# A change to a kernel

A Trainium2 kernel in raw Bass. Each change is traced through the code before it is run; then its result is given, and at the end why.

## The inputs

From the reference program:

~~~python
kernel_name = 'mk_recurrent_d2_jaxref_r8_4446d7'
~~~

The reference program's inputs, by name, type and shape:

~~~text
L0_attn_x: float32 [32, 256, 128]
L0_attn_Wq1: float32 [128, 128]
L0_attn_Wk1: float32 [128, 128]
L0_attn_Wq2: float32 [128, 128]
L0_attn_Wk2: float32 [128, 128]
L0_attn_Wv: float32 [128, 128]
L0_attn_Wout: float32 [128, 128]
L0_ffn_gate_w: float32 [128, 8]
L0_ffn_bias: float32 [8]
L0_ffn_up_w: float32 [8, 128, 512]
L0_ffn_up_b: float32 [8, 512]
L0_ffn_down_w: float32 [8, 512, 128]
L0_ffn_down_b: float32 [8, 128]
L0_ffn_sw_up: float32 [128, 512]
L0_ffn_sb_up: float32 [512]
L0_ffn_sw_down: float32 [512, 128]
L0_ffn_sb_down: float32 [128]
L1_attn_q_w: float32 [128, 128]
L1_attn_k_w: float32 [128, 128]
L1_attn_v_w: float32 [128, 128]
L1_attn_o_w: float32 [128, 128]
L1_attn_o_b: float32 [128]
L1_attn_unity_scale: float32 []
L1_ffn_wg: float32 [128, 8]
L1_ffn_w1: float32 [8, 128, 512]
L1_ffn_b1: float32 [8, 512]
L1_ffn_w2: float32 [8, 512, 128]
L1_ffn_b2: float32 [8, 128]
~~~

## The kernel

This version passes the check below. Parts that the changes do not touch are left out, as marked.

~~~python
from contextlib import ExitStack
import concourse.bass as bass
from concourse import mybir
F32 = mybir.dt.float32
BF16 = mybir.dt.bfloat16
I32 = mybir.dt.int32
ALU = mybir.AluOpType
ACT = mybir.ActivationFunctionType
AX = mybir.AxisListType
P = 128
T = 8192
NT = T // P
NB = 32
E = 8
C = 128
HID = 512
SL = 256
NX0 = 2 * T // SL + E - 1
NX1 = 2 * T // SL
CAP = 2048
NEG = -1.0e30
NU = NB * 6
NG = NT // 4
KEPT = 18
NF = 3
# ... lines 26 to 33 stand in the diff
    v = ap.unsqueeze(axis)
    shape = list(v.shape)
    shape[axis] = n
    return v.to_broadcast(shape)
def route_step(u):
    if u < 0:
        return 7
    if u < 6:
        return 1
    return {10: 1, 11: 1, 16: 1, 22: 1, 28: 1}.get(u, 1 if 29 <= u < 60 else 0)
def scatter_steps():
    steps, n = {}, 0
    for u in range(35, NU):
        for _ in range((1, 1, 2, 1, 0, 0)[u % 6]):
            if n < 2 * NT:
                steps.setdefault(u, []).append((n // 2, n % 2))
                n += 1
    while n < 2 * NT:
        steps.setdefault(NU, []).append((n // 2, n % 2))
        n += 1
    return steps
def masked_before(u):
    return 4 * (u // 6) + (0, 1, 2, 2, 2, 3)[u % 6]
# ... lines 57 to 78 left out
        self.engine, self.sem, self.n = engine, sem, 0
# ... lines 80 to 82 left out
        return self.n
    def wait(self, n=None):
        self.engine.wait_ge(self.sem, self.n if n is None else n)
class Sems:
    pass
class Mem:
    pass
def memory(nc, ctx, a, out):
    m = Mem()
    def sbx(stack, name, shape, dt=F32):
        return stack.enter_context(nc.sbuf_tensor("s_" + name, shape, dt))
    def sb(name, shape, dt=F32):
        return sbx(ctx, name, shape, dt)
    m.a = a
    ps = m.ps = ctx.enter_context(nc.psum_tensor("ps", [P, 4096], F32))
    m.PS = [ps[:, 512 * k:512 * k + 512] for k in range(8)]
    m.PA = ps[:, 0:1024]
    m.PB = [ps[:, 1024 + 1024 * k:2048 + 1024 * k] for k in range(2)]
    m.xd0 = nc.dram_tensor("xd0", (NX0 * SL, C), F32, kind="Internal").ap()
    m.yd0 = nc.dram_tensor("yd0", (NX0 * SL, C), F32, kind="Internal").ap()
    m.xd1 = nc.dram_tensor("xd1", (NX1 * SL + 2 * T, C), F32, kind="Internal").ap()
    m.yd1 = nc.dram_tensor("yd1", (NX1 * SL, C), F32, kind="Internal").ap()
    m.x1d = nc.dram_tensor("x1d", (T, C), F32, kind="Internal").ap().rearrange("(i p) c -> p i c", p=P)
# ... lines 106 to 112 stand in the diff
    small = m.small = sb("small", [P, 160])
    m.slots = sb("slots", [P, 2, NT], I32)
    m.gslot = sb("gslot", [P, 2, NT], I32)
    m.wgt = sb("wgt", [P, 2, NT])
    m.LG = sb("LG", [P, NT, E])
    m.mv = sb("mv", [P, NT, 2])
    m.rstd = sb("rstd", [P, NT])
    m.pw = sb("pw", [P, 2])
    m.scl = sb("scl", [P, 2])
    m.wgA = sb("wgA", [P, 2, E])
    m.bias8 = sb("bias8", [P, E])
    m.w6 = [sb(f"w6{k}", [P, 8, 6]) for k in range(2)]
    m.tmp = [sb(f"tmp{k}", [P, 8]) for k in range(4)]
    m.kst = small[:, 0:8]
    m.iota256 = small[:, 8:72]
    m.tix = small[:, 72:144]
    m.pcol = small[:, 144:145]
    m.eoff = small[:, 146:154]
    m.mk = [small[:, 154 + j:155 + j] for j in range(4)]
    lg_words = m.LG[:].rearrange("p i e -> p (i e)")
    m.idxw, m.idxb = (lg_words[:, 72 * k:72 * k + 72].bitcast(I32) for k in range(2))
    m.UB = lg_words[:, 144:432].rearrange("p (i j) -> p i j", j=4)
    def routing(stack, nm, mem=None):
# ... lines 136 to 140 left out
        SA, TS = mem if mem else (sbx(stack, nm + x, [P, 2 * NT, E]) for x in ("SA", "TS"))
# ... lines 142 to 152 left out
    m.r0.sc = m.SC
# ... lines 154 to 169 left out
    x.X = [sbx(es, f"X0_{k}", [P, 2, C]) for k in range(6)]
# ... lines 171 to 186 left out
    es.close()
    rs_words = m.RS[:]
    taken = [0]
    def from_rs(shape, dt=F32):
        n = shape[0] * (shape[1] if len(shape) == 2 else 1)
        w = n if dt == F32 else n // 2
        v = rs_words[:, taken[0]:taken[0] + w]
        taken[0] += w
        if dt != F32:
            v = v.bitcast(dt)
        return v.rearrange("p (a b) -> p a b", a=shape[0]) if len(shape) == 2 else v
    m.W1 = from_rs([3, P])
    m.OW = from_rs([P])
    m.OB = from_rs([C])
    m.MQ = from_rs([2, P], BF16)
    m.AUG = from_rs([16, P], BF16)
    m.MVt = [from_rs([256], BF16) for k in range(2)]
    m.rs_constants = taken[0]
    m.MM = [from_rs([2, 16]) for k in range(2)]
    m.MR = from_rs([2, 16])
    m.MS = [from_rs([2, P], BF16) for k in range(2)]
    m.SS = from_rs([2 * KEPT, C])
    assert taken[0] <= NT * C
# ... lines 210 to 216 stand in the diff
    m.ON = sbx(bt, "ON", [P, 4, 32])
    m.PX = [sbx(bt, f"PX{k}", [P, 4, 512]) for k in range(2)]
    m.RC = sbx(bt, "RC", [P, 256])
    m.YC = sbx(bt, "YC", [P, 256])
    m.small1 = sbx(bt, "small1", [P, 2 * NT])
    m.mx = sbx(bt, "mx", [P, NT])
    m.r1 = routing(bt, "r1", [m.SS[:, 20 + 8 * k:28 + 8 * k, :].rearrange("p a (i e) -> p (a i) e", e=E) for k in range(2)])
    m.r1.sc = m.LG
    x = m.x1 = Mem()
    x.n, x.base, x.NWB, x.NXB = NX1, NX0, 2, 4
    x.W = [sbx(bt, f"W1_{k}", [P, 2, 512]) for k in range(2)]
    x.X = [sbx(bt, f"X1_{k}", [P, 2, C]) for k in range(4)]
    m.b1s, m.b2s = sbx(bt, "b1s", [P, E, 4]), sbx(bt, "b2s", [P, E, C])
    bt.close()
    xn_words = m.XN[:].rearrange("p i c -> p (i c)")
    def carver():
        used = [0]
        def carve(shape):
            n = 1
            for d in shape:
                n *= d
            v = xn_words[:, used[0]:used[0] + n]
            used[0] += n
# ... lines 240 to 254 left out
def semaphores(nc, ctx):
    s = Sems()
    def sem(name):
        return ctx.enter_context(nc.semaphore(name))
# ... lines 259 to 265 left out
    s.gate, s.gate_exp, s.onehot, s.cnt, s.cnt_sb, s.rank, s.total, s.total_sb, s.low, s.low_used, s.slots, s.idx, s.ub = (
        sem(n) for n in ("gate", "gate_exp", "onehot", "cnt", "cnt_sb", "rank", "total", "total_sb", "low", "low_used",
                         "slots", "idx", "ub"))
    s.zvm, s.proj, s.rt, s.rq, s.ka, s.qm, s.vproj, s.vm, s.sc1, s.ev1, s.mask, s.sc2, s.prod, s.pv, s.yt = (sem(n) for n in (
        "zvm", "proj", "rt", "rq", "ka", "qm", "vproj", "vm", "sc1", "ev1", "mask", "sc2", "prod", "pv", "yt"))
    s.turn, s.xg, s.eup, s.eact, s.edown, s.y = (sem(n) for n in ("turn", "xg", "eup", "eact", "edown", "y"))
    s.W = [[sem(f"l_W{n}_{k}") for k in range((5, 2)[n])] for n in range(2)]
    s.X = [[sem(f"l_X{n}_{k}") for k in range((6, 4)[n])] for n in range(2)]
# ... lines 274 to 280 left out
    s.zw, s.zv, s.xw, s.qp, s.kp, s.vp, s.qs, s.ks, s.vn, s.q4, s.k4 = (sem(n) for n in (
        "zw", "zv", "xw", "qp", "kp", "vp", "qs", "ks", "vn", "q4", "k4"))
    s.scl_a, s.scl, s.max, s.maxv, s.neg, s.mturn, s.mvt = (sem(n) for n in (
        "scl_a", "scl", "max", "maxv", "neg", "mturn", "mvt"))
    s.sc, s.ex, s.wv, s.rec, s.yn, s.o1, s.given = (sem(n) for n in ("sc", "ex", "wv", "rec", "yn", "o1", "given"))
# ... lines 286 to 304 left out
def expert_rows(e, m, s, x, n):
    X, Y = s.X[n], s.Y[n]
    def load(i):
        if i >= x.NXB:
            e.wait_ge(s.turn, x.base + i - x.NXB + 1)
        e.dma_start(x.X[i % x.NXB][:], x.xr[i]).then_inc(X[i % x.NXB], 16)
# ... lines 311 to 338 left out
def second_constants(e, m, s):
    a = m.a
    e.wait_ge(s.oproj, -(-m.rs_constants // 512))
    for d, src in ((m.W1, a["w1a"].rearrange("c (m n) -> c m n", m=3)), (m.OW, a["o_w"]),
# ... lines 343 to 345 left out
                   (m.MVt[0][0:64, :], a["c_mv"].bitcast(BF16)), (m.MVt[1][0:64, :], a["c_mv"].bitcast(BF16))):
        e.dma_start(d, src).then_inc(s.c1, 16)
# ... lines 348 to 395 left out
                e.wait_ge(s.out[p % NF], 16 * (p // NF))
            e.dma_start(m.ZX[p % NF], m.x1d[:, 4 * p:4 * p + 4, :]).then_inc(s.zx[p % NF], 16)
        p = final_pair(t, 2)
        if p is not None:
            e.wait_ge(s.fx, p + 1)
            e.dma_start(m.ov[:, 4 * p:4 * p + 4, :], m.ZX[p % NF]).then_inc(s.out[p % NF], 16)
        if t == MOE_AFTER:
            e.wait_ge(s.scat1, 16 * 2 * NT)
            expert_rows(e, m, s, m.x1, 1)
    for k in range(NF):
        e.wait_ge(s.out[k], 16 * len(range(k, NP, NF)))
def scatter_rows(e, m, xd, sem, i, k):
    e.indirect_dma_start(out=xd, out_offset=bass.IndirectOffsetOnAxis(ap=m.slots[:, k, i:i + 1], axis=0),
                         in_=m.XN[:, i, :], in_offset=None).then_inc(sem, 16)
def query_sum(e, m, s, b, x):
    q, rt = 2 * b + x // 2, m.RT[0]
    e.wait_ge(s.rt, 4 * b + x + 1)
    if q >= 2:
        e.wait_ge(s.qm, q - 1)
    e.tensor_tensor(m.RQ[q % 2][:], rt[:, 0:256], rt[:, 256:512], ALU.add).then_inc(s.rq, 1)
def causal(e, m, s, u):
    sel = m.S1[u % 3][:].rearrange("p (b q) -> p b q", q=P)
    e.wait_ge(s.ev1, u + 1)
# ... lines 419 to 452 stand in the diff
    for k in range(8):
        e.wait_ge(s.var, k + 1)
        e.tensor_tensor(m.rstd[:, 8 * k:8 * k + 8], m.tmp[k % 2][:, 0:8], half.to_broadcast([P, 8]), ALU.pow).then_inc(s.rstd, 1)
        if k == 4:
            query_sum(e, m, s, 0, 0)
        if k == 6:
            query_sum(e, m, s, 0, 2)
    query_sum(e, m, s, 1, 0)
    scatters = scatter_steps()
    for u in range(-1, NU):
        v, b = u % 6, u // 6
        if u >= 0 and v == 1 and b + 1 < NB:
            query_sum(e, m, s, b + 1, 2)
        if v == 5 and 0 <= b < NB - 2:
            query_sum(e, m, s, b + 2, 0)
        if u + 1 < NU and (u + 1) % 6 in (0, 1, 4, 5):
            causal(e, m, s, u + 1)
        for i, k in scatters.get(u, []):
            e.wait_ge(s.slots, 1)
            e.wait_ge(s.zero, 272)
            scatter_rows(e, m, m.xd0, s.scat0, i, k)
    for i, k in scatters.get(NU, []):
        scatter_rows(e, m, m.xd0, s.scat0, i, k)
# ... lines 476 to 491 left out
                        e.wait_ge(s.oproj, g - 2)
                    if g >= 6 and n == 7:
                        e.wait_ge(s.xpose, g + 11)
                    e.indirect_dma_start(out=m.YG[g % 3][:, c, k, :], out_offset=None, in_=m.yd0,
                                         in_offset=bass.IndirectOffsetOnAxis(ap=m.gslot[:, k, 4 * g + c:4 * g + c + 1], axis=0)
                                         ).then_inc(s.yg[g % 3], 16)
        if g >= 3:
            r = g - 3
            e.wait_ge(s.var, 9 + r)
            e.tensor_tensor(m.rstd[:, 4 * r:4 * r + 4], m.tmp[r % 4][:, 0:4], half.to_broadcast([P, 4]), ALU.pow).then_inc(s.rstd, 1)
    barrier(e, s, 5)
    for x in (m.XW[0][:], m.XW[1][:], m.XW[2][:], m.MS[0], m.MS[1]):
        e.memset(x, 0.0).then_inc(s.zw, 1)
    for b in range(3):
        windows(e, m, s, b)
    scatters = scatter_slots()
    for t in range(NB):
        p = final_pair(t, 0)
        rows = scatters.get(t, [])
        if p == 0:
            e.wait_ge(s.edown, NX0 + NX1)
            for k in range(2):
# ... lines 514 to 520 stand in the diff
                e.wait_ge(s.slots, 2)
                scatter_rows(e, m, m.xd1, s.scat1, *rows[sorted(at).index(n)])
            if p is not None and n in GATHER_AT:
                c, r = divmod(GATHER_AT.index(n), 2)
                if p >= NF and c + r == 0:
                    e.wait_ge(s.fcomb, p - NF + 1)
                e.indirect_dma_start(out=m.ZG[p % NF][:, c, r, :], out_offset=None, in_=m.yd1,
                                     in_offset=bass.IndirectOffsetOnAxis(ap=m.gslot[:, r, 4 * p + c:4 * p + c + 1], axis=0)
                                     ).then_inc(s.zg[p % NF], 16)
def route_consts(e, m, s, r):
    e.dma_start(r.low[:], m.a["c_low"]).then_inc(s.const, 16)
    e.dma_start(r.ones[:], m.a["c_ones"]).then_inc(s.const, 16)
def query_masks(e, m, s, b, kind, js):
    q = 2 * b + kind
    e.wait_ge(s.rq, q + 1)
    if b >= 2:
        e.wait_ge((s.sc1, s.sc2)[kind], 6 * (b - 1))
    for j in js:
        i = e.mul(m.QM[b % 2][:, kind, j, :], m.RQ[q % 2][:], m.mk[j])
        if j == 3:
            i.then_inc(s.qm, 1)
def value_copy(e, m, s, b):
# ... lines 543 to 549 stand in the diff
def first_scores_copy(e, m, s, u):
    e.wait_ge(s.sc1, u + 1)
    if u >= 3:
        e.wait_ge(s.prod, u - 2)
    e.mul(m.S1[u % 3][:], m.PA, 1.0 / 64.0).then_inc(s.ev1, 1)
def queries_copy(e, m, s, b):
    e.wait_ge(s.qp, b + 1)
    if b >= 2:
# ... lines 558 to 582 stand in the diff
    src = m.PS[7].rearrange("p (g h d) -> p g h d", g=16, h=4)
    e.wait_ge(s.vp, b + 1)
    e.wait_ge(s.zv, 2)
    if b >= 2:
        e.wait_ge(s.wv, 2 * (b - 1))
    e.copy(dst, src).then_inc(s.vn, 1)
def maximum_copy(e, m, s, b):
# ... lines 590 to 596 stand in the diff
        e.wait_ge(s.sc, 2 * n + half + 1)
        if b >= 1 and half == 0:
            e.wait_ge(s.wv, n - 1)
        e.activation(m.PX[hp][:, 2 * half:2 * half + 2, :].rearrange("p r n -> p (r n)"),
                     m.ps[:, (2 + 2 * half) * 512:(4 + 2 * half) * 512], ACT.Exp, scale=m.scl[:, 0:1]).then_inc(s.ex, 1)
def expert_act(e, m, s, x, n, func, bias):
    if n == 0:
        e.wait_ge(s.ub, 1)
    else:
        e.wait_ge(s.bb, 32)
    for i in range(x.n):
        for j in range(4):
            e.wait_ge(s.eup, 4 * (x.base + i) + j + 1)
            if x.base + i >= 2:
                e.wait_ge(s.edown, x.base + i - 1)
            e.activation(x.HH[i % 2][:, j, :], m.PS[j][:, 0:SL], func, bias=bias(i, j)).then_inc(s.eact, 1)
        if n == 1 and i % 8 == 4 and 16 <= i + 4 < x.n:
            second_weights(e, m, s, (i + 4) // 8)
def shared_act(e, m, s, g):
    if g >= 2:
        e.wait_ge(s.sdown, g - 1)
    for j in range(4):
        e.wait_ge(s.sup, 4 * g + j + 1)
        e.activation(m.H[g % 2][:, j, :], m.PS[(4 * g + j) % 3], ACT.Gelu, bias=m.sbu[:, j:j + 1]).then_inc(s.hact, 1)
def end_act(e, m, s, g, k):
# ... lines 622 to 628 left out
    if k == 1:
        e.wait_ge(s.xpose, 17 + g)
        e.copy(m.XT[:, g * 512:g * 512 + 512], m.PS[7][:]).then_inc(s.xt, 1)
    if k == 2:
        e.wait_ge(s.lg1, g + 1)
        e.copy(m.LG[:, 4 * g:4 * g + 4, :].rearrange("p c n -> p (c n)"), m.PS[7][:, 0:4 * E]).then_inc(s.lg_sb, 1)
def scalar_program(e, m, s):
    a = m.a
    for dst, src in ((m.ident[:], a["c_ident"]), (m.small[:], a["c_small"]), (m.wgA[:, 0, :], a["g0"]),
                     (m.wgA[:, 1, :], a["g1"]), (m.bias8[:], a["bias"].partition_broadcast(P)),
                     (m.scl[:], a["us"].partition_broadcast(P))):
        e.dma_start(dst, src).then_inc(s.const, 16)
    e.wait_ge(s.const, 96)
    e.copy(m.identb[:], m.ident[:])
    e.dma_start(m.upb[:], a["up_b"].rearrange("e (p j) -> p e j", j=4)).then_inc(s.upb, 16)
    route_consts(e, m, s, m.r0)
    for g in range(16):
        e.wait_ge(s.xpose, g + 1)
        e.copy(m.XT[:, g * 512:g * 512 + 512], m.PS[g % 2][:]).then_inc(s.xt, 1)
# ... lines 648 to 653 left out
    for u in range(-1, NU + 4):
# ... lines 655 to 667 left out
        if v == 2 and b >= 1:
            e.wait_ge(s.pv, 3 * b)
            e.copy(m.RS[:, (b - 1) * 256:b * 256], m.PS[6][:, 0:256]).then_inc(s.yt, 1)
    expert_act(e, m, s, m.x0, 0, ACT.Gelu, lambda i, j: m.UB[:, i, j:j + 1])
    e.wait_ge(s.sw, 80)
    shared_act(e, m, s, 0)
    for g in range(NG + 5):
        if 0 <= g - 5 < NG:
            end_act(e, m, s, g - 5, 1)
        if g + 1 < NG:
            shared_act(e, m, s, g + 1)
        if 0 <= g - 5 < NG:
            end_act(e, m, s, g - 5, 2)
        if 0 <= g - 1 < NG:
            end_act(e, m, s, g - 1, 0)
    barrier(e, s, 5)
    e.activation(m.scl[:, 1:2], m.scl[:, 0:1], ACT.Exp, scale=-1.0).then_inc(s.scl_a, 1)
    e.dma_start(m.small1[:], m.a["c_tok"]).then_inc(s.const, 16)
    route_consts(e, m, s, m.r1)
    queries_copy(e, m, s, 0)
    e.wait_ge(s.gate, 2)
    e.activation(m.LG[:], m.LG[:], ACT.Exp).then_inc(s.gate_exp, 1)
    keys_copy(e, m, s, 0)
    keys_apart(e, m, s, 0)
# ... lines 692 to 713 stand in the diff
            if p >= NF:
# ... lines 715 to 721 stand in the diff
    O, O2, SA, TS, pos, sf, base = r.O, r.O2, r.SA, r.TS, r.pos, r.sf, r.base
    c1, s2 = SA[:, 0:NT, :], SA[:, NT:2 * NT, :]
    flat = TS.rearrange("p i e -> p (i e)")
    mm = flat[:, 0:2 * NT].rearrange("p (k i) -> p k i", k=2)
    rr = flat[:, 2 * NT:3 * NT]
    k3 = bcast(m.kst, 1, NT)
    cur = r.sc[:]
    for k in range(2):
        o.wait()
        o.mark(e.tensor_reduce(mm[:, k, :], cur, AX.X, ALU.max))
        yield
        o.wait()
        o.mark(e.tensor_tensor(c1, cur, bcast(mm[:, k, :], 2, E), ALU.is_equal))
        yield
        o.wait()
        o.mark(e.tensor_tensor(c1, c1, k3, ALU.mult))
        yield
        o.wait()
        o.mark(e.tensor_reduce(rr, c1, AX.X, ALU.max))
        yield
        o.wait()
        if k == 0:
# ... lines 744 to 761 left out
    bank = m.PS[7]
    e.wait_ge(s.cnt, layer + 1)
    e.tensor_copy(r.cnt[:], bank[:, 0:E]).then_inc(s.cnt_sb, 1)
    yield
    e.wait_ge(s.cnt_sb, layer + 1)
# ... lines 767 to 769 left out
    ex, inc, cnt = TS, SA, base[:, 3, :]
# ... lines 771 to 776 left out
    for k in range(2):
        half = ex[:, k * NT:(k + 1) * NT, :]
        e.wait_ge(s.low, 2 * layer + k + 1)
        e.tensor_tensor(half, r.O[:, k, :, :], bank[:].rearrange("p (i e) -> p i e", e=E), ALU.mult).then_inc(s.low_used, 1)
        yield
    e.wait_ge(s.low_used, 2 * layer + 2)
    o.mark(e.tensor_reduce(pos[:], ex, AX.X, ALU.add))
    yield
    if layer == 0:
# ... lines 786 to 788 left out
        o.mark(e.tensor_reduce(base[:, 0, :], b64, AX.X, ALU.add))
# ... lines 790 to 803 left out
    o.mark(e.tensor_tensor(ex, O2, bcast(bs, 1, 2 * NT), ALU.mult))
    yield
    o.wait()
    o.mark(e.tensor_reduce(sf[:], ex, AX.X, ALU.add))
# ... lines 808 to 842 left out
def gate_first(e, m, s, o):
    sc, base = m.SC, m.r0.base
    e.wait_ge(s.logits, 1)
    e.wait_ge(s.const, 96)
    e.tensor_tensor(sc[:], m.PS[6][:].rearrange("p (i e) -> p i e", e=E), bcast(m.bias8[:], 1, NT), ALU.add).then_inc(s.gate, 1)
    e.wait_ge(s.gate_exp, 1)
    o.mark(e.tensor_scalar(sc[:], sc[:], 1.0, None, ALU.add))
    o.wait()
    o.mark(e.reciprocal(sc[:], sc[:]))
# ... lines 852 to 854 left out
    eid, oh, ixf = (sc[:].rearrange("p i e -> p (i e)")[:, 72 * q:72 * (q + 1)] for q in range(3))
    o.wait()
    o.mark(e.tensor_reduce(eid, m.big[:].rearrange("p e i -> p i e"), AX.X, ALU.add))
# ... lines 858 to 880 left out
def gate_second(e, m, s, o):
    mx, sc = m.mx, m.LG
    o.mark(e.tensor_reduce(mx[:], sc[:], AX.X, ALU.max))
    o.wait()
    e.tensor_tensor(sc[:], sc[:], bcast(mx[:], 2, E), ALU.subtract).then_inc(s.gate, 1)
# ... lines 886 to 888 left out
    o.mark(e.tensor_reduce(mx[:], sc[:], AX.X, ALU.add))
# ... lines 890 to 892 left out
    o.mark(e.tensor_tensor(sc[:], sc[:], bcast(mx[:], 2, E), ALU.mult))
    yield
    yield from route_dve(e, m, s, o, m.r1, 1)
def statistics(e, m, s, o, i0, n, src, w6, tmp):
    done = [o.mark(e.bn_stats(w6[:, k, :], src[:, k, :])) for k in range(n)]
# ... lines 898 to 903 left out
def normalise(e, m, s, i0, n, src):
    for k in range(n):
        i = e.tensor_scalar(m.XN[:, i0 + k, :], src[:, k, :], m.mv[:, i0 + k, 0:1], m.rstd[:, i0 + k:i0 + k + 1],
# ... lines 907 to 920 left out
def end_dve(e, m, s, o, g, k):
    U, YG, X, am = m.U[g % 2], m.YG[g % 3], m.XB[g % 5], m.am[g % 2]
    if k == 0:
# ... lines 924 to 937 left out
        o.mark(e.tensor_reduce(am[:, 0:4], U[:], AX.X, ALU.max, apply_absolute_value=True))
        o.wait()
        o.mark(e.tensor_scalar(am[:, 4:8], am[:, 0:4], 0.1, 1e-6, ALU.mult, ALU.add))
        o.wait()
        o.mark(e.reciprocal(am[:, 0:4], am[:, 4:8]))
        o.wait()
        e.tensor_scalar(am[:, 4:8], am[:, 0:4], 0.05, None, ALU.mult).then_inc(s.u, 1)
    if k == 1:
        e.wait_ge(s.tanh, g + 1)
        o.mark(e.scalar_tensor_tensor(U[:], m.EX[g % 2][:], 1.0, U[:], ALU.add, ALU.mult))
        o.wait()
        e.wait_ge(s.oproj, g + 1)
        for c in range(4):
            i = e.scalar_tensor_tensor(U[:, c, :], m.PS[(6, 3)[g % 2]][:, c * P:(c + 1) * P], am[:, 4 + c:5 + c], U[:, c, :],
                                       ALU.mult, ALU.mult)
        i.then_inc(s.p6, 1)
        e.wait_ge(s.p6, g + 1)
        e.wait_ge(s.xb[g % 5], 16 * (g // 5 + 1))
        e.tensor_tensor(X[:], U[:], X[:], ALU.add).then_inc(s.x1, 1)
        e.wait_ge(s.x1, g + 1)
        if g >= 4:
            e.wait_ge(s.rstd, 8 + g - 3)
        statistics(e, m, s, o, 4 * g, 4, X, m.w6[g % 2], m.tmp[g % 4])
# ... lines 961 to 973 stand in the diff
    e.wait_ge(s.maxv, 4 * b + 4)
    if b >= 2:
        e.wait_ge(s.mturn, b - 1)
    o.mark(e.tensor_copy(high, MM))
    o.wait()
    o.mark(e.tensor_tensor(MR, MM, high, ALU.subtract))
    o.wait()
    o.mark(e.tensor_copy(middle, MR))
    o.wait()
    e.tensor_tensor(low, MR, middle, ALU.subtract).then_inc(s.neg, 1)
def divide_second(e, m, s, b):
    e.wait_ge(s.wv, 2 * b + 2)
    e.reciprocal(m.RC[:], m.PS[6][:, 256:512]).then_inc(s.rec, 1)
    e.wait_ge(s.rec, b + 1)
    if b >= 1:
        e.wait_ge(s.o1, b)
    e.tensor_tensor(m.YC[:], m.PS[6][:, 0:256], m.RC[:], ALU.mult).then_inc(s.yn, 1)
def keep_second(e, m, s, b):
    at = 2 * (b % KEPT)
    e.wait_ge(s.o1, b + 1)
    if b >= KEPT:
        e.wait_ge(s.taken, (b - KEPT) // 2 + 1)
    e.tensor_tensor(m.SS[:, at:at + 2, :], m.PS[6][:, 0:256].rearrange("p (c n) -> p c n", c=2), bcast(m.OB, 1, 2),
                    ALU.add).then_inc(s.given, 1)
def combine_last(e, m, s, o, p):
    z = p % NF
    U, ZG = m.ZU[z], m.ZG[z]
# ... lines 1001 to 1010 left out
def gate_last(e, m, s, p):
    z, at = p % NF, 4 * (p % (KEPT // 2))
    U = m.ZU[z]
# ... lines 1014 to 1045 left out
def vector_program(e, m, s):
# ... lines 1047 to 1079 left out
            if v in (0, 2) and b + 1 < NB:
                rotate(e, m, s, b + 1, 2 + v // 2)
            if v in (4, 5) and b + 2 < NB:
                rotate(e, m, s, b + 2, v - 4)
    expert_dve(e, m, s, m.x0, 0, lambda i: m.DBt[i % 5][:])
    e.wait_ge(s.sw, 80)
    for g in range(NG + 3):
        if 0 <= g - 3 < NG:
            end_dve(e, m, s, o, g - 3, 2)
        if g < NG:
            end_dve(e, m, s, o, g, 0)
        if 0 <= g - 1 < NG:
            end_dve(e, m, s, o, g - 1, 1)
    barrier(e, s, 5)
    gate = gate_second(e, m, s, o)
    next(gate)
    for x in (m.VN[0], m.VN[1], m.ON):
        e.memset(x[:], 0.0).then_inc(s.zv, 1)
    e.wait_ge(s.zv, 3)
    e.memset(view(m.ON[:], 0, [[40, 4], [1, 8]]), 1.0).then_inc(s.zv, 1)
    e.wait_ge(s.scl_a, 1)
    o.mark(e.tensor_scalar(m.scl[:, 1:2], m.scl[:, 1:2], 1.0, None, ALU.add))
    o.wait()
# ... lines 1103 to 1113 stand in the diff
        if t + 1 < NB:
# ... lines 1115 to 1130 stand in the diff
                pass
        if p is not None:
            gate_last(e, m, s, p)
        if t == MOE_AFTER:
            divide_second(e, m, s, t)
            keep_second(e, m, s, t)
            expert_dve(e, m, s, m.x1, 1, lambda i: m.b2s[:, i // 8, :])
def route_counts(e, m, s, r, layer):
    bank = m.PS[7]
    e.wait_ge(s.onehot, layer + 1)
    e.wait_ge(s.const, (128, 176)[layer])
    for x in range(E):
        i = e.matmul(bank[:, x:x + 1], r.O2[:, :, x], r.ones[:, 0:1], start=(x == 0), stop=(x == E - 1), skip_group_check=True)
    i.then_inc(s.cnt, 1)
def route_total(e, m, s, r):
    e.wait_ge(s.cnt_sb, 1)
    e.matmul(m.PS[7][:, 0:E], r.ones[:], r.cnt[:], start=True, stop=True).then_inc(s.total, 1)
def route_ranks(e, m, s, r, layer, k):
    bank = m.PS[7]
    e.wait_ge(s.rank, layer + 1)
    e.matmul(bank, r.low[:], r.O[:, k, :, :].rearrange("p i e -> p (i e)"), start=True, stop=False)
    e.matmul(bank, r.ones[:], r.SA[:, k * NT:(k + 1) * NT, :].rearrange("p i e -> p (i e)"), start=False,
             stop=True).then_inc(s.low, 1)
def projection(e, m, s, b, x):
# ... lines 1155 to 1157 left out
    elif 4 * b + x >= 1:
        e.wait_ge(s.rt, 4 * b + x)
    if x == 0 and b == ROUTED_BY[0]:
        e.wait_ge(s.cnt_sb, 1)
    if x == 0 and b == ROUTED_BY[1]:
        e.wait_ge(s.total_sb, 1)
    if x == 0 and b in ROUTED_BY[2:]:
        e.wait_ge(s.low_used, ROUTED_BY.index(b) - 1)
    xt = m.XT[:, b * 256:b * 256 + 256]
    e.matmul(m.PS[7][:, 0:256], m.W0[:, 2 * x, :], xt, start=True, stop=True)
    e.matmul(m.PS[7][:, 256:512], m.W0[:, 2 * x + 1, :], xt, start=True, stop=True).then_inc(s.proj, 1)
def values(e, m, s, b):
    e.wait_ge(s.rt, 4 * b + 3)
    for c in range(2):
        i = e.matmul(m.PS[7][:, c * P:(c + 1) * P], m.XT[:, b * 256 + c * P:b * 256 + (c + 1) * P], m.W0[:, 8, :],
# ... lines 1173 to 1196 left out
            i = scores(w, 0, t)
            if t == 1:
                i.then_inc(s.sc1, 1)
        if u >= 0:
            i = scores(u, 1, t)
            if t == 1:
                i.then_inc(s.sc2, 1)
def weigh_first(e, m, s, q, heads):
    b, pair = q // 3, q % 3
    kc, qc = (0, 0, 1)[pair], (0, 1, 1)[pair]
    e.wait_ge(s.prod, 2 * q + 2)
    e.wait_ge(s.vm, b + 1)
    if pair == 0 and b >= 1:
        e.wait_ge(s.yt, b)
    if q == 0:
        e.wait_ge(s.gate, 1)
    for h in heads:
        for c in range(4):
            i = e.matmul(m.PS[6][32 * c:32 * c + 32, qc * P:(qc + 1) * P], m.VM[b % 2][:, kc, 4 * c + h, :],
                         m.PP[(2 * q + c // 2) % 4][:, (c % 2) * 512 + h * P:(c % 2) * 512 + (h + 1) * P],
                         start=(pair == 0 and h == 0), stop=(h == 3 and pair != 1), skip_group_check=True)
    if heads[-1] == 3:
        i.then_inc(s.pv, 1)
# ... lines 1220 to 1275 stand in the diff
    e.wait_ge(s.mvt, b + 1)
    for r in range(4):
        for x in range(2):
            i = e.matmul(m.PS[2 + r][:, x * 256:(x + 1) * 256], m.AUG[:, 4 * r + 2 * hp + x, :], m.MVt[k], start=False,
                         stop=True, skip_group_check=True)
        if r % 2 == 1:
            i.then_inc(s.sc, 1)
def weigh(e, m, s, b, hp):
    P4, PX = m.PS[6], m.PX[hp]
    e.wait_ge(s.ex, 4 * b + 2 * hp + 2)
    e.wait_ge(s.vn, b + 1)
    e.wait_ge(s.zv, 4)
    if hp == 0 and b >= 1:
        e.wait_ge(s.given, b)
    for x in range(2):
        hh = 2 * hp + x
        for qb in range(4):
            for c in range(4):
                e.matmul(P4[32 * c:32 * c + 32, qb * 64:qb * 64 + 64], m.VN[b % 2][:, qb, 4 * c + hh, :],
                         PX[:, c, x * 256 + qb * 64:x * 256 + qb * 64 + 64],
                         start=(hh == 0 and qb == 0), stop=(hh == 3), skip_group_check=True)
        for c in range(4):
            i = e.matmul(P4[32 * c:32 * c + 32, 256:512], m.ON[:, hh, :], PX[:, c, x * 256:x * 256 + 256],
                         start=False, stop=(hh == 3), skip_group_check=True)
    i.then_inc(s.wv, 1)
def output_second(e, m, s, b):
# ... lines 1302 to 1304 left out
    i.then_inc(s.o1, 1)
def expert_pe(e, m, s, x, n):
    PS = m.PS
# ... lines 1308 to 1314 left out
    def turn(i):
        e.wait_ge(s.X[n][i % x.NXB], 16 * (i // x.NXB + 1))
        if x.base + i >= 2:
            e.wait_ge(s.xg, x.base + i - 1)
        for t in range(2):
            ins = e.transpose(PS[6 + i % 2][:, t * P:(t + 1) * P], x.X[i % x.NXB][:, t, :], m.ident[:])
# ... lines 1321 to 1346 left out
def shared_up(e, m, s, g):
    for j in range(4):
# ... lines 1349 to 1351 left out
        e.matmul(m.PS[n % 3], m.swu[:, j * P:(j + 1) * P], m.XT[:, g * 512:(g + 1) * 512], start=True, stop=True).then_inc(s.sup, 1)
# ... lines 1353 to 1364 left out
def end_pe(e, m, s, g, k):
# ... lines 1366 to 1379 left out
    if k == 2:
        e.wait_ge(s.xt, 17 + g)
        for c in range(4):
            x = 4 * g + c
            i = e.matmul(m.PS[7][:, c * E:(c + 1) * E], m.XT[:, x * P:(x + 1) * P], m.wgA[:, 1, :], start=True, stop=True)
        i.then_inc(s.lg1, 1)
def tensor_program(e, m, s):
    PS = m.PS
    e.wait_ge(s.const, 96)
    for k in range(8):
# ... lines 1390 to 1398 left out
        for t in range(8 * k, 8 * k + 8):
            i = e.matmul(PS[6][:, t * E:(t + 1) * E], m.XT[:, t * P:(t + 1) * P], m.wgA[:, 0, :], start=True, stop=True)
# ... lines 1401 to 1410 left out
    for u in range(-1, NU + 4):
# ... lines 1412 to 1427 left out
        if v == 3 and b + 2 in ROUTED_BY:
# ... lines 1429 to 1432 left out
            elif stage == 1:
                route_total(e, m, s, m.r0)
            else:
                route_ranks(e, m, s, m.r0, 0, stage - 2)
        if v == 4 and b + 2 < NB:
            projection(e, m, s, b + 2, 0)
    e.wait_ge(s.yt, NB)
    expert_pe(e, m, s, m.x0, 0)
    e.wait_ge(s.sw, 80)
    shared_up(e, m, s, 0)
    for g in range(NG + 5):
        if g + 1 < NG:
            shared_up(e, m, s, g + 1)
        if 0 <= g - 5 < NG:
            end_pe(e, m, s, g - 5, 2)
        if g < NG:
            shared_down(e, m, s, g)
        if 0 <= g - 1 < NG:
            end_pe(e, m, s, g - 1, 0)
        if 0 <= g - 4 < NG:
            end_pe(e, m, s, g - 4, 1)
    barrier(e, s, 5)
    for b in range(2):
        queries_second(e, m, s, b)
# ... lines 1457 to 1504 stand in the diff
    with ExitStack() as ctx:
        m = memory(nc, ctx, a, out)
        s = semaphores(nc, ctx)
        sync_program(nc.sync, m, s)
        scalar_program(nc.scalar, m, s)
        vector_program(nc.vector, m, s)
        gpsimd_program(nc.gpsimd, m, s)
        tensor_program(nc.tensor, m, s)
def _bf16(x):
    import numpy as np
    u = np.ascontiguousarray(x, np.float32).view(np.uint32)
    return ((u + 0x7FFF + ((u >> 16) & 1)) >> 16).astype(np.uint16)
def _rounded(x):
    import numpy as np
    return (_bf16(x).astype(np.uint32) << 16).view(np.float32)
def _constants():
    import numpy as np
    f = np.float32
    c = {"c_ident": np.eye(P, dtype=f), "c_ones": np.ones((P, P), f), "c_low": np.triu(np.ones((P, P), f), 1)}
    sm = np.zeros((P, 160), f)
    sm[:, 0:8] = 8 - np.arange(8)
    sm[:, 8:72] = 256 * np.arange(64)
    sm[:, 72:144] = np.arange(72)
# ... lines 1528 to 1540 left out
    cs[:, 0:256] = co.T[d % 4]
    cs[:, 256:] = si.T[d % 4] * np.where(d < 4, f(1), f(-1))[:, None]
# ... lines 1543 to 1549 left out
    mk = np.zeros((64, 4, 64), f)
    for q in range(4):
        qs = 64 * q + np.arange(64)
        ok = (np.arange(P)[None, :] < 64) | (np.abs(qs[:, None] - key[q][None, :]) <= 8)
        m = np.where(ok, f(0), f(NEG))
        mq[64 * (q % 2):64 * (q % 2) + 64, q // 2, :] = m
        mk[:, q, :] = m.T[64:128]
    c["c_mq"] = _bf16(mq.reshape(P, 2 * P))
    c["c_mv"] = _bf16(mk.reshape(64, 256))
# ... lines 1559 to 1567 left out
def kernel(**inputs):
# ... lines 1569 to 1575 left out
    for n in ("Wq1", "Wk1", "Wq2", "Wk2"):
        w = g["L0_attn_" + n].T
        mats += [w, w[:, swap]]
    mats += [g["L0_attn_Wv"].T]
    arrays = {
        "x": g["L0_attn_x"].reshape(T, C),
        "w0": np.concatenate(mats, axis=1),
        "wout": g["L0_attn_Wout"].T,
# ... lines 1584 to 1594 left out
    out = nc.dram_tensor("out_0", (T, C), mb.dt.float32, kind="ExternalOutput").ap()
# ... lines 1596 to 1598 left out
~~~

## The check

Each version is built for the chip and then run in the instruction-level simulator with its race detector on. The run must end, and the outputs must be finite and agree with the reference within bounds. A version can fail by a data race, a semaphore race, a deadlock, NaN or inf, wrong values, a read of memory that it has not written, or a refusal by the build. The simulator fills memory that was never written with NaN and refuses most reads of bytes that still belong to an earlier tile.

## Change 1, to the kernel above

~~~diff
--- before.py
+++ after.py
@@ -26,8 +26,8 @@
 MOE_AFTER = 15
 ROUTED_BY = [3, 4, 5, 6]
 NP = NB // 2
-SCATTER_AT = [7, 5, 0, 1, 2, 3, 4, 6, 8, 9]
-GATHER_AT = [0, 1, 2, 3, 4, 6, 8, 9]
+SCATTER_AT = [9, 8, 7, 5, 6, 3, 2, 4, 1, 0]
+GATHER_AT = [0, 1, 2, 3, 4, 5, 6, 7]
 def view(ap, off, dims):
     return bass.AP(tensor=ap.tensor, offset=ap.offset + off, ap=[list(ap.ap[0])] + [list(d) for d in dims])
 def bcast(ap, axis, n):
@@ -106,7 +106,8 @@
     m.xv = a["x"].rearrange("(i p) c -> p i c", p=P)
     m.ov = out.rearrange("(i p) c -> p i c", p=P)
     m.XN = sb("XN", [P, NT, C])
-    m.XT = sb("XT", [P, T])
+    m.XTp = sb("XT", [P, T + 16])
+    m.XT = m.XTp[:, 8:8 + T]
     m.RS = sb("RS", [P, T])
     m.ident = sb("ident", [P, P])
     m.identb = sb("identb", [P, P], BF16)
@@ -210,7 +211,7 @@
     bt = ExitStack()
     m.XW = [sbx(bt, f"XW{k}", [P, 4, P]) for k in range(3)]
     m.QS = [sbx(bt, f"QS{k}", [P, 256]) for k in range(2)]
-    m.KS = [sbx(bt, f"KS{k}", [P, 4, P]) for k in range(2)]
+    m.KS = [sbx(bt, f"KS{k}", [P, 4, P]) for k in range(3)]
     m.Q4 = [sbx(bt, f"Q4{k}", [P, 4, 256]) for k in range(2)]
     m.K4 = [sbx(bt, f"K4{k}", [P, 4, 4, P]) for k in range(2)]
     m.VN = [sbx(bt, f"VN{k}", [P, 4, 16, 32]) for k in range(2)]
@@ -419,34 +420,31 @@
     e.affine_select(out=sel, in_=sel, pattern=[[0, 8], [1, P]], compare_op=ALU.is_ge, fill=0.0, base=0,
                     channel_multiplier=-1).then_inc(s.mask, 1)
 def windows(e, m, s, b):
-    src, dst = m.XT[:], m.XW[b % 3][:].rearrange("p q n -> p (q n)")
+    src, dst = m.XTp[:], m.XW[b % 3][:].rearrange("p q n -> p (q n)")
     e.wait_ge(s.zw, 3)
     if b >= 3:
         e.wait_ge(s.kp, b - 2)
         e.wait_ge(s.vp, b - 2)
-    e.tensor_copy(view(dst, 0, [[128, 4], [1, 64]]), view(src, b * 256, [[0, 4], [4, 64]]))
-    for q in range(4):
-        lo, n = max(64 * q - 8, 0), 20 - 2 * (q in (0, 3))
-        o = 128 * q + 64 + (6 if q == 0 else 0)
-        i = e.tensor_copy(view(dst, o, [[3, n], [1, 3]]), view(src, b * 256 + lo + 1, [[4, n], [1, 3]]))
-    i.then_inc(s.xw, 1)
+    e.tensor_copy(view(dst, 0, [[128, 4], [1, 64]]), view(src, b * 256 + 8, [[0, 4], [4, 64]]))
+    e.tensor_copy(view(dst, 64, [[128, 4], [3, 20], [1, 3]]), view(src, b * 256 + 1, [[64, 4], [4, 20], [1, 3]])
+                  ).then_inc(s.xw, 1)
 def slot_moment(e, s, t, n):
-    if n == 0:
-        e.wait_ge(s.mturn, t + 1)
-    elif n == 1:
-        e.wait_ge(s.qp, min(t + 3, NB))
-    elif n == 3 and t >= 1:
+    if n == 0 and t >= 1:
         e.wait_ge(s.wv, 2 * t)
-    elif n == 4 and t + 1 < NB:
-        e.wait_ge(s.max, 4 * (t + 1) + 2)
-    elif n in (2, 5, 6):
-        e.wait_ge(s.sc, 4 * t + {2: 2, 5: 3, 6: 4}[n])
-    elif n == 7 and t >= 1:
-        e.wait_ge(s.o1, t)
+    elif n in (1, 2, 5, 6):
+        e.wait_ge(s.sc, 4 * t + {1: 1, 2: 2, 5: 3, 6: 4}[n])
+    elif n == 3:
+        e.wait_ge(s.kp, min(t + 3, NB))
+    elif n == 4:
+        e.wait_ge(s.wv, 2 * t + 1)
+    elif n == 7:
+        e.wait_ge(s.mturn, min(t + 2, NB))
     elif n == 8:
-        e.wait_ge(s.wv, 2 * t + 1)
+        e.wait_ge(s.qp, min(t + 4, NB))
 def gpsimd_program(e, m, s):
     half = m.pw[:, 0:1]
+    e.memset(m.XTp[:, 0:8], 0.0)
+    e.memset(m.XTp[:, T + 8:T + 16], 0.0).then_inc(s.zvm, 1)
     e.memset(m.zero[:], 0.0).then_inc(s.zero_ready, 1)
     for k in range(2):
         e.memset(m.VM[k][:], 0.0).then_inc(s.zvm, 1)
@@ -514,7 +512,7 @@
                 e.wait_ge(s.Y[1][k], 16 * len(range(k, NX1, 2)))
         at = SCATTER_AT[10 - len(rows):]
         for n in range(10):
-            if n == 3 and t + 3 < NB:
+            if n == 4 and t + 3 < NB:
                 windows(e, m, s, t + 3)
             slot_moment(e, s, t, n)
             if n in at:
@@ -543,7 +541,7 @@
     dst = view(m.VM[b % 2][:], 0, [[128, 8], [40, 4], [1, 8]])
     src = m.PS[7][:, 0:256].rearrange("p (g h d) -> p g h d", g=8, h=4)
     e.wait_ge(s.vproj, b + 1)
-    e.wait_ge(s.zvm, 2)
+    e.wait_ge(s.zvm, 3)
     if b >= 2:
         e.wait_ge(s.pv, 3 * (b - 1))
     e.copy(dst, src).then_inc(s.vm, 1)
@@ -558,25 +556,26 @@
         e.wait_ge(s.max, 4 * (b - 1))
         e.wait_ge(s.q4, b - 1)
     e.copy(m.QS[b % 2][:], m.PS[7][:, 0:256]).then_inc(s.qs, 1)
-def queries_apart(e, m, s, b):
+def queries_apart(e, m, s, b, js):
     e.wait_ge(s.qs, b + 1)
     if b >= 2:
         e.wait_ge(s.sc, 4 * (b - 1))
-    for j in range(4):
+    for j in js:
         i = e.mul(m.Q4[b % 2][:, j, :], m.QS[b % 2][:], m.mk[j])
-    i.then_inc(s.q4, 1)
+        if j == 3:
+            i.then_inc(s.q4, 1)
 def keys_copy(e, m, s, b):
     e.wait_ge(s.kp, b + 1)
-    if b >= 2:
-        e.wait_ge(s.sc, 4 * (b - 1))
-        e.wait_ge(s.k4, b - 1)
-    e.copy(m.KS[b % 2][:].rearrange("p q n -> p (q n)"), m.PS[7]).then_inc(s.ks, 1)
+    if b >= 3:
+        e.wait_ge(s.sc, 4 * (b - 2))
+        e.wait_ge(s.k4, b - 2)
+    e.copy(m.KS[b % 3][:].rearrange("p q n -> p (q n)"), m.PS[7]).then_inc(s.ks, 1)
 def keys_apart(e, m, s, b):
     e.wait_ge(s.ks, b + 1)
     if b >= 2:
         e.wait_ge(s.max, 4 * (b - 1))
     for j in range(4):
-        i = e.mul(m.K4[b % 2][:, j, :, :], m.KS[b % 2][:], m.mk[j])
+        i = e.mul(m.K4[b % 2][:, j, :, :], m.KS[b % 3][:], m.mk[j])
     i.then_inc(s.k4, 1)
 def value_pad(e, m, s, b):
     dst = view(m.VN[b % 2][:], 0, [[128, 16], [40, 4], [1, 8]])
@@ -590,7 +589,7 @@
     e.wait_ge(s.mturn, b + 1)
     if b >= 2:
         e.wait_ge(s.sc, 4 * (b - 1))
-    e.copy(m.MVt[b % 2][64:128, :], m.PS[0][64:128, 0:128].bitcast(BF16)).then_inc(s.mvt, 1)
+    e.copy(m.MVt[b % 2][64:128, :], m.PS[7][64:128, 256:384].bitcast(BF16)).then_inc(s.mvt, 1)
 def exponents(e, m, s, b, hp):
     n = 2 * b + hp
     for half in range(2):
@@ -692,22 +691,19 @@
     value_pad(e, m, s, 0)
     queries_copy(e, m, s, 1)
     keys_copy(e, m, s, 1)
-    queries_apart(e, m, s, 0)
+    queries_apart(e, m, s, 0, range(4))
     keys_apart(e, m, s, 1)
+    queries_copy(e, m, s, 2)
+    maximum_copy(e, m, s, 0)
     e.wait_ge(s.scl, 1)
     for t in range(NB + 1):
         if t < NB:
-            maximum_copy(e, m, s, t)
             exponents(e, m, s, t, 0)
-        if t + 2 < NB:
-            queries_copy(e, m, s, t + 2)
-        if t + 1 < NB:
-            queries_apart(e, m, s, t + 1)
-        if t < NB:
-            exponents(e, m, s, t, 1)
         if t + 2 < NB:
             keys_copy(e, m, s, t + 2)
             keys_apart(e, m, s, t + 2)
+        if t + 1 < NB:
+            value_pad(e, m, s, t + 1)
         p = final_pair(t, 1)
         if p is not None:
             e.wait_ge(s.fcomb, p + 1)
@@ -715,7 +711,14 @@
                 e.wait_ge(s.fex, p - NF + 1)
             e.activation(m.ZE[p % NF], m.ZU[p % NF], ACT.Tanh, scale=0.5).then_inc(s.ftanh, 1)
         if t + 1 < NB:
-            value_pad(e, m, s, t + 1)
+            queries_apart(e, m, s, t + 1, (0, 1))
+        if t < NB:
+            exponents(e, m, s, t, 1)
+        if t + 1 < NB:
+            queries_apart(e, m, s, t + 1, (2, 3))
+            maximum_copy(e, m, s, t + 1)
+        if t + 3 < NB:
+            queries_copy(e, m, s, t + 3)
         if t == MOE_AFTER:
             expert_act(e, m, s, m.x1, 1, ACT.Relu, lambda i, j: m.b1s[:, i // 8, j:j + 1])
 def route_dve(e, m, s, o, r, layer):
@@ -961,13 +964,14 @@
     if k == 2:
         e.wait_ge(s.rstd, 9 + g)
         normalise(e, m, s, 4 * g, 4, X)
-def maxima_dve(e, m, s, b, k):
-    hf, rp = k // 2, k % 2
-    e.wait_ge(s.max, 4 * b + k + 1)
-    if b >= 2 and k == 0:
-        e.wait_ge(s.neg, b - 1)
-    e.tensor_reduce(m.MM[b % 2][:, hf, 8 * rp:8 * rp + 8], m.ps[:, 0:1024].rearrange("p (x n) -> p x n", x=8),
-                    AX.X, ALU.max).then_inc(s.maxv, 1)
+def maxima_dve(e, m, s, b, hf):
+    n = 2 * b + hf
+    for rp in (1, 0):
+        e.wait_ge(s.max, 2 * n + 2 - rp)
+        if b >= 2 and hf == 0 and rp == 1:
+            e.wait_ge(s.neg, b - 1)
+        e.tensor_reduce(m.MM[b % 2][:, hf, 8 * rp:8 * rp + 8],
+                        m.ps[:, 1024 * rp:1024 * rp + 1024].rearrange("p (x n) -> p x n", x=8), AX.X, ALU.max).then_inc(s.maxv, 1)
 def split_max(e, m, s, o, b):
     MM, MR, MS = m.MM[b % 2], m.MR, m.MS[b % 2]
     high, middle, low = (MS[:, :, 64 + 16 * p:80 + 16 * p] for p in range(3))
@@ -1103,11 +1107,11 @@
     o.mark(e.reciprocal(m.scl[:, 1:2], m.scl[:, 1:2]))
     o.wait()
     e.tensor_scalar(m.scl[:, 0:1], m.scl[:, 1:2], 8.0 ** -0.5, None, ALU.mult).then_inc(s.scl, 1)
+    for hf in range(2):
+        maxima_dve(e, m, s, 0, hf)
+    split_max(e, m, s, o, 0)
     for _ in range(14):
         next(gate)
-    for k in range(4):
-        maxima_dve(e, m, s, 0, k)
-    split_max(e, m, s, o, 0)
     for t in range(NB + 1):
         for _ in range((2, 1, 1)[t] if t < 3 else 0):
             next(gate)
@@ -1115,16 +1119,13 @@
             maxima_dve(e, m, s, t + 1, 0)
         if t >= 1 and t - 1 != MOE_AFTER:
             divide_second(e, m, s, t - 1)
-        if t + 1 < NB:
-            maxima_dve(e, m, s, t + 1, 1)
         p = final_pair(t, 1)
         if p is not None:
             combine_last(e, m, s, o, p)
         if t >= 1 and t - 1 != MOE_AFTER:
             keep_second(e, m, s, t - 1)
         if t + 1 < NB:
-            maxima_dve(e, m, s, t + 1, 2)
-            maxima_dve(e, m, s, t + 1, 3)
+            maxima_dve(e, m, s, t + 1, 1)
             split_max(e, m, s, o, t + 1)
         if t == 2:
             for _ in gate:
@@ -1220,56 +1221,68 @@
 def queries_second(e, m, s, b):
     if b == 0:
         e.wait_ge(s.c1, 112)
-    if b == 2:
+    elif b == 2:
         e.wait_ge(s.ks, 2)
-        e.wait_ge(s.cnt_sb, 2)
-    elif b >= 1:
+    else:
         e.wait_ge(s.vn, max(b - 1, 1))
-    if b in (3, 4):
-        e.wait_ge(s.low_used, b)
     e.matmul(m.PS[7][:, 0:256], m.W1[:, 0, :], m.XT[:, b * 256:b * 256 + 256], start=True, stop=True).then_inc(s.qp, 1)
 def keys_second(e, m, s, b):
     e.wait_ge(s.xw, b + 1)
     e.wait_ge(s.qs, b + 1)
+    if b >= 2:
+        e.wait_ge(s.mvt, b - 1)
+    if b == 2:
+        e.wait_ge(s.cnt_sb, 2)
+    if b in (3, 4):
+        e.wait_ge(s.low_used, b)
     e.matmul(m.PS[7], m.W1[:, 1, :], m.XW[b % 3][:].rearrange("p q n -> p (q n)"), start=True, stop=True).then_inc(s.kp, 1)
 def values_second(e, m, s, b):
+    e.wait_ge(s.xw, b + 1)
     e.wait_ge(s.ks, min(b + 2, NB) if b else 1)
+    if b == NB - 1:
+        e.wait_ge(s.mvt, NB - 1)
     for q in range(4):
         i = e.matmul(m.PS[7][:, q * P:(q + 1) * P], m.XW[b % 3][:, q, :], m.W1[:, 2, :], start=True, stop=True)
     i.then_inc(s.vp, 1)
-def maxima_pe(e, m, s, b, k):
-    x2, hf, rp = b % 2, k // 2, k % 2
-    if k == 0:
+def maxima_pe(e, m, s, b, hf):
+    x2 = b % 2
+    if hf == 0:
         e.wait_ge(s.qs, b + 1)
         e.wait_ge(s.k4, b + 1)
-        if b >= 1:
-            e.wait_ge(s.mvt, b)
-    if 4 * b + k >= 1:
-        e.wait_ge(s.maxv, 4 * b + k)
+        if b >= 2:
+            e.wait_ge(s.ex, 4 * (b - 2) + 3)
+    elif b >= 1:
+        e.wait_ge(s.ex, 4 * (b - 1) + 1)
+    if 2 * b + hf >= 1:
+        e.wait_ge(s.maxv, 2 * (2 * b + hf))
     for q2 in range(2):
-        for x in range(2):
-            r, qb = 2 * rp + x, 2 * hf + q2
-            e.matmul(m.PS[x][64 * q2:64 * q2 + 64, :], m.QS[x2][32 * r:32 * r + 32, qb * 64:qb * 64 + 64],
+        for r in range(4):
+            qb = 2 * hf + q2
+            e.matmul(m.PS[r][64 * q2:64 * q2 + 64, :], m.QS[x2][32 * r:32 * r + 32, qb * 64:qb * 64 + 64],
                      m.K4[x2][32 * r:32 * r + 32, :, qb, :], start=True, stop=False, skip_group_check=True)
-    for x in range(2):
-        near = m.PS[x].rearrange("p (h n) -> p h n", h=4)[:, :, 64:128]
+    for r in (2, 3, 0, 1):
+        near = m.PS[r].rearrange("p (h n) -> p h n", h=4)[:, :, 64:128]
         i = e.matmul(near, m.identb[:], bcast(m.MQ[:, hf, 64:128], 1, 4), start=False, stop=True, skip_group_check=True)
-    i.then_inc(s.max, 1)
+        if r % 2 == 1:
+            i.then_inc(s.max, 1)
 def turn_max(e, m, s, b):
     e.wait_ge(s.neg, b + 1)
+    if b >= 1:
+        e.wait_ge(s.vn, b + 1)
     for hf in range(2):
-        i = e.transpose(m.PS[0][:, hf * 64:hf * 64 + 64].bitcast(BF16), m.MS[b % 2][:, hf, :], m.identb[:])
+        i = e.transpose(m.PS[7][:, 256 + hf * 64:256 + hf * 64 + 64].bitcast(BF16), m.MS[b % 2][:, hf, :], m.identb[:])
     i.then_inc(s.mturn, 1)
 def second_scores(e, m, s, b, hp):
     k = b % 2
     e.wait_ge(s.q4, b + 1)
     e.wait_ge(s.ks, b + 1)
+    e.wait_ge(s.maxv, min(4 * (b + 1) + 2 * hp + 1, 4 * NB))
     if 2 * b + hp >= 1:
         e.wait_ge(s.ex, 4 * b + 2 * hp)
     for qb in range(4):
         for r in range(4):
             out = m.PS[2 + r].rearrange("p (x q n) -> p x q n", x=2, q=4)[:, :, qb, :]
-            e.matmul(out, m.KS[k][32 * r:32 * r + 32, qb, :], m.Q4[k][32 * r:32 * r + 32, 2 * hp:2 * hp + 2, qb * 64:qb * 64 + 64],
+            e.matmul(out, m.KS[b % 3][32 * r:32 * r + 32, qb, :], m.Q4[k][32 * r:32 * r + 32, 2 * hp:2 * hp + 2, qb * 64:qb * 64 + 64],
                      start=(qb == 0), stop=False, skip_group_check=True)
 def less_maximum(e, m, s, b, hp):
     k = b % 2
@@ -1457,48 +1470,48 @@
         keys_second(e, m, s, b)
         if b == 0:
             values_second(e, m, s, 0)
-    e.wait_ge(s.ks, 2)
+    queries_second(e, m, s, 2)
+    for hf in range(2):
+        maxima_pe(e, m, s, 0, hf)
+    turn_max(e, m, s, 0)
+    e.wait_ge(s.qs, 3)
+    e.wait_ge(s.mvt, 1)
     route_counts(e, m, s, m.r1, 1)
-    for k in range(4):
-        maxima_pe(e, m, s, 0, k)
     for t in range(NB + 1):
-        if t < NB:
-            second_scores(e, m, s, t, 0)
-            turn_max(e, m, s, t)
-        if t + 2 < NB:
-            queries_second(e, m, s, t + 2)
-        if t < NB:
-            less_maximum(e, m, s, t, 0)
         if t + 1 < NB:
             maxima_pe(e, m, s, t + 1, 0)
         if t >= 1 and t - 1 != MOE_AFTER:
             weigh(e, m, s, t - 1, 1)
-        if t + 1 < NB:
-            maxima_pe(e, m, s, t + 1, 1)
         if t < NB:
-            second_scores(e, m, s, t, 1)
-            less_maximum(e, m, s, t, 1)
+            second_scores(e, m, s, t, 0)
+            less_maximum(e, m, s, t, 0)
+        if t + 2 < NB:
+            keys_second(e, m, s, t + 2)
         if t >= 1 and t - 1 != MOE_AFTER:
             output_second(e, m, s, t - 1)
         if t + 1 < NB:
-            maxima_pe(e, m, s, t + 1, 2)
-        if t + 2 < NB:
-            keys_second(e, m, s, t + 2)
+            maxima_pe(e, m, s, t + 1, 1)
+            values_second(e, m, s, t + 1)
         if t < NB:
             weigh(e, m, s, t, 0)
+            second_scores(e, m, s, t, 1)
+            less_maximum(e, m, s, t, 1)
         if t + 1 < NB:
-            maxima_pe(e, m, s, t + 1, 3)
-            values_second(e, m, s, t + 1)
+            turn_max(e, m, s, t + 1)
+        if t + 3 < NB:
+            queries_second(e, m, s, t + 3)
         if t < 2:
-            e.wait_ge(s.vn, t + 2)
+            e.wait_ge(s.qs, t + 4)
+            e.wait_ge(s.mvt, t + 2)
             route_ranks(e, m, s, m.r1, 1, t)
         if t == MOE_AFTER:
             weigh(e, m, s, t, 1)
             output_second(e, m, s, t)
+            e.wait_ge(s.maxv, 4 * t + 8)
             e.wait_ge(s.ex, 4 * t + 4)
-            e.wait_ge(s.maxv, 4 * t + 8)
             e.wait_ge(s.given, t + 1)
-            e.wait_ge(s.vn, t + 2)
+            e.wait_ge(s.mvt, t + 2)
+            e.wait_ge(s.qs, t + 4)
             expert_pe(e, m, s, m.x1, 1)
             e.wait_ge(s.y, NX0 + NX1)
 def program(nc, a, out):
~~~

### Trace

1. Hunks in order.
- Slot tables `SCATTER_AT` and `GATHER_AT` are changed.
- `XT` becomes a slice of `XTp` [P, T+16]. `KS` goes from 2 to 3 buffers.
- `windows` becomes two copies. `slot_moment` changes its waits. Two pad memsets add one `zvm` increment, and `windows(t+3)` moves to n == 4.
- `value_copy` waits `zvm` 3. `queries_apart` is split by `js`. `keys_copy` uses KS[b % 3]. `maximum_copy` reads PS[7] columns 256:384.
- The ACT, DVE and PE loops are reordered. Maxima use banks 0-3 in two halves. `turn_max` writes PS[7].

2. Pads and `zvm`. GpSimd memsets `XTp[:, 0:8]` and `XTp[:, T+8:T+16]`, then both VM buffers, so `zvm` ends at 3, as `value_copy` waits. Both pads are read only after `barrier(e, s, 5)`, by the same engine. All of XT is written before that barrier too.

3. Window indices. The source starts at b*256+1 in XTp, with dims [64,4],[4,20],[1,3]. The lowest index is 1 (b=0). The highest, at b=31, is 7936+1+192+76+2 = 8207, inside 8208. Old q=1 read XT at b*256+56+1; new reads XTp at b*256+1+64, the same element. Old q=0 began at column 70 with XT offset 1; new column 70 is i=2, XTp offset 9, the same. The near copy is a 3-D free pattern of fp32 in SBUF, legal for GpSimd.

4. Do the newly filled columns matter? For q=0 columns 64-69, and for q=3 the last six of the 60, they now hold neighbouring blocks' tokens or the zero pad instead of zeros. An unmasked zero key would have added exp of a shifted zero to the denominator, so these columns should already carry NEG. The key table is left out; finite score plus -1e30 still gives weight zero. Nothing printed contradicts this.

5. Maxima layout. Row group r goes to PS[r], and `max` is incremented after r=3, then after r=1. The DVE takes rp=1 first, on `2*n+1`, reading words 1024:2048 (banks 2, 3), then rp=0 on `2*n+2`. MM columns 8rp..8rp+7 cover r=2rp, 2rp+1, as before. Each b gives 4 of `max` and 4 of `maxv`.

6. Sharing banks 2 and 3.
- maxima(b,0) at t=b-1 follows scores(b-2,1). Exponent half 0 of that is `ex` 4(b-2)+3, the value waited.
- maxima(b,1) follows scores(b-1,0), and waits 4(b-1)+1. For b=1, hf=0, `maxv` 4 covers the previous contents.
- scores(t,0) waits `maxv` 4(t+1)+1, the bank 2-3 reduction. scores(t,1) waits 4(t+1)+3. At t=31 both cap at 128, which is reached.
Every handover of these banks is ordered. At t=16, after the experts, banks 0-3 follow the PE's last down matmuls, which consume ACT's reads; the expert body is partly left out.

7. Buffers. keys_copy(b) reuses the buffer of b-3, and waits `sc` 4(b-2) and `k4` b-2, which cover scores and apart of b-3. queries_copy(t+3) reuses QS of t+1: `max` 4(t+2) and `q4` t+2 cover both readers. K4, Q4, MVt and VN still wait for the use two blocks back.

8. Prologue as a possible cycle. The PE does queries 0, keys 0, values 0, queries 1, keys 1, queries 2 (`ks` 2), maxima 0, turn 0, then waits `qs` 3 and `mvt` 1. ACT supplies `k4` 1 and `ks` 2 before its queries_copy(2), which needs `max` 4. The DVE does maxima 0 and the split before the fourteen gate steps, having passed `gate` already. turn 0 then gives `mturn` 1, and ACT gives `mvt` 1. The counts then meet `onehot`, and `cnt_sb` 2 comes at the head of t=0, before keys(2) needs it.

9. Middle trip t=10.
- PE maxima(11,0) has `qs` and `k4` 12 from ACT's t=9.
- keys(12) has `xw` 13 (windows(12) at t=9), `qs` 13 and `mvt` 11.
- values(11) needs `ks` 13, which ACT posts right after exponents(10,0).
- weigh(10,0) needs `given` 10, which the DVE posts before maxima(11,1).
- turn(11) needs `neg` 12 and `vn` 12. ACT's maximum_copy(11) comes after exponents(10,1). queries(13) follows, then queries_copy(13).
No wait points forward in a circle. At the end, keys(31) is at t=29, and values(31) at t=30 waits `mvt` 31.

10. Routing on bank 7. ranks 0 at the end of t=0 waits `qs` 4 and `mvt` 2; keys(3) waits `low_used` 3. ranks 1 is followed by keys(4) with `low_used` 4. No bank 7 write falls between.

11. GpSimd slots. n=3 waits keys(t+2), which needs windows(t+2) from the previous trip. n=4's windows(t+3) needs `kp` and `vp` t+1. n=7 waits `mturn` t+2, n=8 `qp` t+4; both come before the experts at t=15. Could an early scatter hold windows back while waiting for `slots` 2? For a cycle that needs rows at t<2; `scatter_slots` is left out. Its 128 rows, at up to 10 a trip, fit t=3 to 15.

12. Is bank 7 safe at bank level? turn_max(t+1) writes columns 256:384 and the next PE instruction, queries(t+3), writes 0:256 with only `vn` waited. ACT's maximum_copy(t+1) may be reading 256:384. The bytes are disjoint, but the bank and quadrants are the same; the Trainium skill's PSUM page says such an overlap raises a collision. Likewise turn_max(0) against queries_copy(2). In likely timing they miss: ACT still has exponents(t,1) half 1 and two multiplies before the copy, and in the prologue two reductions and the split separate them. No order is stated, though.

13. Data integrity there: queries' start clears bits only, so the 256:384 data survives until the copy; keys(t+3) waits `mvt` t+2 before overwriting.

14. Weighing. Waits, indices and buffer reuse agree at every place traced. Space grows by 64 bytes plus one 2 KiB buffer, with no total available. The riskiest access is the bank 7 one: byte overlap is closed by `e.wait_ge(s.mvt, b - 1)` in `keys_second`, but a bank-level conflict is left to timing. The forecast is a pass, with an unordered bank conflict as the main alternative.

Verdict before the run: it passes the check (chance of passing: 60 in 100).

### Result

The version failed with a data race.

~~~text
PsumBankConflict: PSUM bank conflict (core 0): PE WRITE(ps) and the earlier Activation READ(ps) both use PSUM bank 7, partitions 0-31, and nothing orders them: the earlier instruction is Activation instruction #1006 and engine PE is only synchronized with Activation instructions through #997.
Prior Instruction I-4829 : ACT TensorCopy wait:S[q4]>=1 out=[dt.float32@s_QS0_set:[[256, 128], [1, 256]]] in=[dt.float32@ps_set+3584:[[4096, 128], [1, 256]]]  update:S[qs]++1
Current Instruction I-21732 :  PE Matmult wait:S[neg]>=1 out=[dt.bfloat16@ps_set+7680:[[8192, 128], [1, 128]]] in=[dt.bfloat16@s_identb_set:[[128, 128], [1, 128]], dt.bfloat16@s_RS_set+4288:[[16384, 128], [1, 128]]] start_tensor_calc=True stop_tensor_calc=True is_transpose=True tile_size=(128, 128) tile_position=(0, 0) 
~~~

## Trying a fix

Step 12 found it: `turn_max(0)` writes bank 7 at +7680 bf16, word 3840, while `queries_copy(2)`, Activation #1006, reads words from 3584; PE is synchronized only through #997. Each side needs the copy's semaphore before the write: `qs` 3 here, `mvt` b - 1 in `queries_second`.

~~~diff
--- before.py
+++ after.py
@@ -1226,4 +1226,6 @@
     else:
         e.wait_ge(s.vn, max(b - 1, 1))
+    if b >= 3:
+        e.wait_ge(s.mvt, b - 1)
     e.matmul(m.PS[7][:, 0:256], m.W1[:, 0, :], m.XT[:, b * 256:b * 256 + 256], start=True, stop=True).then_inc(s.qp, 1)
 def keys_second(e, m, s, b):
@@ -1474,6 +1476,6 @@
     for hf in range(2):
         maxima_pe(e, m, s, 0, hf)
+    e.wait_ge(s.qs, 3)
     turn_max(e, m, s, 0)
-    e.wait_ge(s.qs, 3)
     e.wait_ge(s.mvt, 1)
     route_counts(e, m, s, m.r1, 1)
~~~

`queries_copy(2)` needs only `max` 4 and `q4` 1, both posted without `turn_max(0)`, so the earlier `qs` wait cannot circle. In the trips, `maximum_copy(t+1)` needs scores and the turn that PE has already issued, and precedes `queries_copy(t+3)`, so the `mvt` wait is met too. Later turns are covered by the `qs` and `ks` waits of keys and values, and by `turn_max`'s own `vn` wait. The main risk is a second fault hidden in left-out lines, such as the key mask or space. Chance of passing: 80 in 100.

The patched version passed the check.

The run confirms both waits together; neither hunk ran alone, so the `mvt` hunk, for a pair that the message does not show, is unproven by itself, and the patched version was not run on a chip. The patch cures the fault. It gives up the overlap of `queries_second` with `maximum_copy`. The forecast's "needs only `max` 4 and `q4` 1" is false: `e.wait_ge(s.qp, b + 1)` also asks for `qp` 3, posted before the turn.

## Why change 1 failed

By the Trainium skill's PSUM page, two engines in one bank and quadrant at one time raise `PSUM_COLLISION`, even at disjoint columns, and colliding reads mostly return wrong data. The chip hazard is therefore real, though whether these two instructions overlap on hardware was not run. In the earlier kernel `turn_max` wrote `m.PS[0]`, a bank that the query reads never touch.

The trace in hindsight. Step 12 had the reported pair and the right rule. It then wrote "In likely timing they miss", and step 14 left the conflict "to timing" and forecast a pass. The unchecked assumption was that a likely gap between instructions could satisfy a race detector that asks for an ordering. For b = 0 `turn_max` has only `e.wait_ge(s.neg, b + 1)`, and nothing in the chain behind that wait includes the query copy.

Step 14 says rightly that `e.wait_ge(s.mvt, b - 1)` in `keys_second` closes only the byte overlap. It orders later whole-bank writes, and neither of the two pairs in step 12. Step 8 checked the same prologue only for a cycle, where its answer holds. Step 9 places `qs` 12 in ACT's t=9, but `queries_copy(11)` runs at t=8, since the call is `queries_copy(e, m, s, t + 3)`; the wait is met all the same.

The other pair in step 12, `queries(t+3)` against `maximum_copy(t+1)`, was also unordered. The patched version orders it with the `mvt` wait in `queries_second`.

To carry over. When a change moves an access into a PSUM bank that other engines use, pair every access to that bank and quadrant across engines, disjoint columns included, and demand a semaphore chain for each pair. A gap in expected timing closes none of them.
